# A change to a kernel

A Trainium2 kernel in raw Bass. Each change is traced through the code before it is run; then its result is given, and at the end why.

## The inputs

The reference program's inputs, by name, type and shape:

~~~text
x: float32 [3125, 256]
src: int32 [53125]
dst: int32 [53125]
L0_gnn_w: float32 [1]
L0_gnn_W1: float32 [64, 256]
L0_gnn_W2: float32 [32, 64]
L0_gnn_W3: float32 [256, 32]
L0_mix_Wq: float32 [256, 256]
L0_mix_Wkv: float32 [512, 256]
L0_mix_Wproj: float32 [256, 256]
L0_mix_bproj: float32 [256]
L0_ffn_router_w: float32 [8, 256]
L0_ffn_w1: float32 [8, 256, 256]
L0_ffn_b1: float32 [8, 256]
L0_ffn_w2: float32 [8, 256, 256]
L0_ffn_b2: float32 [8, 256]
~~~

## The kernel

This version passes the check below. Parts that the changes do not touch are left out, as marked.

~~~python
from contextlib import ExitStack
import concourse.bass as bass
import concourse.mybir as mybir
from concourse.alu_op_type import AluOpType as ALU
F32, F16, BF16 = mybir.dt.float32, mybir.dt.float16, mybir.dt.bfloat16
F32R = mybir.dt.float32r
I32, U32 = mybir.dt.int32, mybir.dt.uint32
ACT = mybir.ActivationFunctionType
AX_X = mybir.AxisListType.X
N, D = 3125, 256
NE = 53125
TP = 125
NT = N // TP
J = 5
G = NT // J
EC = NE // TP
P = 128
H1, H2 = 64, 32
NX = 8
HD = 32
NH = D // HD
EPS = 1e-5
MAGIC = 12582912.0
CA, CB = 3 * TP, 2 * TP
SPAN = [(0, CA), (CA, CA + CB)]
WR = J * TP + 1
SPAN_R = [(0, 314), (314, WR)]
W = 5
NG = N // W
NB = NG // TP
GT = TP // W
CODE = 16384
KW = 126
BLOCKS = [(0, 4), (4, 8), (8, 12), (12, 16), (16, 20), (20, 24), (24, 25)]
NBLK = len(BLOCKS)
TURNS = [(0, 7), (7, 13), (13, 19), (19, 25)]
NTURN = len(TURNS)
HALF_TILES = 12
CTX0 = 128
assert NG == NB * TP and GT * W == TP and NE % TP == 0
def build(nc, a, out):
    ztab = nc.dram_tensor("ztab", (N, 3 * H1), BF16, kind="Internal").ap()
    codes = nc.dram_tensor("codes", (NE, 1), F32, kind="Internal").ap()
    with ExitStack() as ctx:
        def sb(name, shape, dt=F32):
            return ctx.enter_context(nc.sbuf_tensor(name, shape, dt))
        def sem(name):
            return ctx.enter_context(nc.semaphore(name))
        bank = [ctx.enter_context(nc.psum_tensor(f"bank{i}", [P, 512], F32)) for i in range(8)]
        agg = bank[0:3]
        lg_ps = bank[3]
        m0, m1, h0, h1 = bank[4:8]
        y0, y1, spare = bank[0:3]
        chunk_ps = (m0, m1)
        turn_ps = (h0, h1)
        mix_ps = h1
        hbank = (m0, m1, h0)
        c0, c1 = h1, lg_ps
        yslot = [b[0:TP, 0:D] for b in (y0, y1)]
        by_token = [c0[0:TP, 0:D], c0[0:TP, D:2 * D], c1[0:TP, 0:D], c1[0:TP, D:2 * D], c0[0:TP, 0:D]]
        class Region:
            def __init__(self, name, words, rounded=False):
                with nc.sbuf_tensor(name, [P, words], F32) as first:
                    self.t, self.at, self.words = first, 0, words
                self.rounded = sb(name + "_r", [P, words], F32R)
            def restart(self):
                self.at = 0
                return self
            def take_rounded(self, rows, n):
                self.at += n
                assert self.at <= self.words
                return self.rounded[0:rows, self.at - n:self.at]
            def take(self, rows, n, dt=F32):
                words = n if dt in (F32, I32) else (n + 1) // 2
                v = self.t[0:rows, self.at:self.at + words]
                self.at += words
                assert self.at <= self.words
                return v if dt == F32 else v.bitcast(dt)[:, 0:n]
        xb = sb("xb", [TP, NT, D])
        r = Region("region_z", NT * H1 + NT * 3 * H1 // 2)
        z = r.take(TP, NT * H1).rearrange("p (t h) -> p t h", t=NT)
# ... lines 82 to 84 left out
        r = Region("region_q", NT * 2 * TP)
        qp_all = r.take(P, NT * 2 * TP).rearrange("p (t n) -> p t n", t=NT)
        r.restart()
        hT = r.take(P, 4 * J * TP).rearrange("p (s f n) -> p s f n", s=2, f=2)
        r = Region("region_a", GT * (KW + P) + NT * P + N + 1)
        koh = r.take(P, 2 * GT * KW, BF16).rearrange("p (s c n) -> p s c n", s=2, c=GT)
        loh = r.take(P, 2 * GT * P, BF16).rearrange("p (s c n) -> p s c n", s=2, c=GT)
        adj = r.take(P, 2 * NT * P, BF16).rearrange("p (s t n) -> p s t n", s=2, t=NT)
        adjT = r.take(P, 2 * N, BF16).rearrange("p (s n) -> p s n", s=2)
        r.restart()
        h1T = r.take(P, (HALF_TILES + 1) * TP)
        x2 = r.take(TP, J * D).rearrange("p (j d) -> p j d", j=J)
        tk = r.take(TP, J * D).rearrange("p (j d) -> p j d", j=J)
        acc = r.take(TP, J * D).rearrange("p (j d) -> p j d", j=J)
        t_hi = r.take_rounded(P, 2 * WR).rearrange("p (k n) -> p k n", k=2)
        t_lo = r.take_rounded(P, 2 * WR).rearrange("p (k n) -> p k n", k=2)
        combT = r.take(NX, J * TP)
        lgT = r.take(NX, J * TP)
        wide = r.take(TP, 2 * J * D).rearrange("p (s j d) -> p s j d", s=2, j=J)
        r.restart()
        spill_rows = r.take(TP, 3 * H1, BF16).rearrange("p (s h) -> p s h", s=3)
        spill_l = r.take(TP, TP, BF16)
        spill_t = r.take(TP, NT + 1, BF16)[:, 0:NT]
        spill_dst = r.take(TP, 1, I32)
        spill_rhs = r.take(TP, N + 1, BF16)[:, 0:N]
        r = Region("region_w1", NX * 2 * D)
        src = r.take(TP, EC, I32)
        gid = r.take(TP, EC)
        rnd = r.take(TP, EC)
        code = r.take(TP, EC)
        diag = r.take(TP, TP)
# ... lines 116 to 156 left out
        ident = sb("ident", [P, P])
# ... lines 158 to 177 left out
        start_i = sb("start_i", [TP, NB], I32)
        held = sb("held", [TP, 1])
        unheld = sb("unheld", [P, 1])
        spill = sb("spill", [P, 1], I32)
        keys = sb("keys", [P, NG, 2], BF16)
        locs = sb("locs", [P, NG, 2], BF16)
        zr = sb("zr", [TP, J, H1])
        mout = sb("mout", [P, 2, D])
        mctx = sb("mctx", [P, 2, P])
        ksum = sb("ksum", [P, 2])
        ksum_of = sb("ksum_of", [P, 2, NH])
        den = sb("den", [TP, 2, NT * NH])
        qn = sb("qn", [P, 2, 2 * TP])
        stats2 = sb("stats2", [TP, J, 6])
        mv2 = sb("mv2", [TP, J, 2])
        std2 = sb("std2", [TP, J])
        rstd2 = sb("rstd2", [TP, J])
        shift2 = sb("shift2", [TP, J])
        lg = sb("lg", [TP, J, NX])
        top = sb("top", [TP, J, NX])
        top_at = sb("top_at", [TP, J, NX], U32)
        top_atf = sb("top_atf", [TP, J, NX])
        ex = sb("ex", [TP, J, NX])
        exs = sb("exs", [TP, J])
        pw = sb("pw", [TP, J, 2])
# ... lines 203 to 212 left out
        t1_ready, t1_copied, zq_ready, z_copied, q_read, kv_ready, k_read, v_read = map(sem, (
            "t1_ready", "t1_copied", "zq_ready", "z_copied", "q_read", "kv_ready", "k_read", "v_read"))
        k_done, qp_done, ctx_used, ctx_ready, ctx_masked, mout_ready, mout_done = map(sem, (
            "k_done", "qp_done", "ctx_used", "ctx_ready", "ctx_masked", "mout_ready", "mout_done"))
        zstep, zparts_done, ztab_stored = map(sem, ("zstep", "zparts_done", "ztab_stored"))
# ... lines 218 to 223 left out
        pad_zeroed, wident_done, koh_done, loh_done, chunk_ready, adj_done = map(sem, (
            "pad_zeroed", "wident_done", "koh_done", "loh_done", "chunk_ready", "adj_done"))
        turn_ready, adjT_act, adjT_dve, summed, agg_ready = map(sem, (
            "turn_ready", "adjT_act", "adjT_dve", "summed", "agg_ready"))
        den_ready, den_inv, widened, den_spread, qn_done, mix_ready, mix_added = map(sem, (
            "den_ready", "den_inv", "widened", "den_spread", "qn_done", "mix_ready", "mix_added"))
# ... lines 230 to 240 left out
        def column(tile):
            return (tile % HALF_TILES) * TP if tile < 2 * HALF_TILES else HALF_TILES * TP
        def rows_of(tile):
            half = tile // HALF_TILES if tile < 2 * HALF_TILES else 0
            return half * H1, (half + 1) * H1
        def block_out(i):
            if i == NBLK - 1:
                return lg_ps[0:H1, 0:TP]
            half = i // 3
            return agg[i % 3][half * H1:(half + 1) * H1, 0:4 * TP]
        def turned_tiles(n, w):
            return turn_ps[n % 2][:].bitcast(BF16)[:, 0:w * P].rearrange("p (t n) -> p t n", t=w)
        block = ctx.enter_context(nc.Block())
        @block.sync
        def _(sp):
            sp.sem_inc(stored, 16)
            def load_x(g):
                rows = a["x"].rearrange("(g t p) d -> g p t d", p=TP, g=G)[g]
                sp.dma_start(xb[0:112, g * J:(g + 1) * J, :], rows[0:112]).then_inc(x_in[g], 16)
                sp.dma_start(xb[112:TP, g * J:(g + 1) * J, :], rows[112:TP]).then_inc(x_in[g], 16)
            load_x(0)
            sp.dma_start(src, a["src"].rearrange("(p c) -> p c", p=TP)).then_inc(edges_in, 16)
# ... lines 263 to 266 left out
            for g in range(1, G):
                load_x(g)
            sp.dma_start(wself[:], a["w"].rearrange("(a b) -> a b", a=1).to_broadcast([TP, 1])).then_inc(gnn_in, 16)
            sp.dma_start(w2g[0:H1, :], a["W2T"]).then_inc(gnn_in, 16)
            sp.dma_start(w2g[H1:2 * H1, :], a["W2T"]).then_inc(gnn_in, 16)
            sp.dma_start(w3g[:], a["W3T"]).then_inc(gnn_in, 16)
            sp.dma_start(bp[:], a["bp"].rearrange("(a d) -> a d", a=1).to_broadcast([TP, D])).then_inc(mix_in, 16)
            sp.dma_start(wp[:], a["WpT"].rearrange("(k p) h -> p k h", p=P)).then_inc(mix_in, 16)
            sp.wait_ge(codes_done, 1)
# ... lines 276 to 294 left out
        def _(pool):
            nc.gpsimd.memset(epsc[:], EPS).then_inc(eps_set, 1)
            nc.gpsimd.memset(ident[:], 0.0).then_inc(pool_step, 1)
            nc.gpsimd.memset(same_head[:], 1.0).then_inc(pool_step, 1)
            nc.gpsimd.memset(ones[:], 1.0)
            nc.gpsimd.memset(zeros[:], 0.0)
            pool.wait_ge(pool_step, 2)
            nc.gpsimd.affine_select(out=ident[:], in_=ident[:], compare_op=ALU.not_equal, fill=1.0, base=0,
                                    pattern=[[-1, P]], channel_multiplier=1).then_inc(pool_set, 1)
# ... lines 304 to 312 left out
            nc.gpsimd.affine_select(out=blocks, in_=blocks, compare_op=ALU.is_ge, fill=0.0, base=0,
                                    pattern=[[-HD, P // HD], [0, HD]], channel_multiplier=1).then_inc(pool_step, 1)
            pool.wait_ge(pool_step, 3)
            nc.gpsimd.affine_select(out=blocks, in_=blocks, compare_op=ALU.is_ge, fill=0.0, base=HD - 1,
                                    pattern=[[HD, P // HD], [0, HD]], channel_multiplier=-1)
            pool.wait_ge(pool_set, 1)
            nc.gpsimd.tensor_copy(ident16[:], ident[:]).then_inc(pool_set, 1)
            for s in range(2):
                last = nc.gpsimd.memset(adj[:, s, :, TP:P], 0.0)
            last.then_inc(pad_zeroed, 1)
            def keep(t):
                pool.wait_ge(xn_done, t + 1)
                nc.gpsimd.tensor_tensor(xb[:, t, :], xb[:, t, :], xn[:, t % 2, :], ALU.add).then_inc(xn_added, 1)
            def split_z(g):
                here = slice(g * J, (g + 1) * J)
                pool.wait_ge(z_copied, (g + 1) * J)
                nc.gpsimd.tensor_copy(zparts[:, here, 0, :], z[:, here, :]).then_inc(zstep, 1)
                pool.wait_ge(zstep, g * 3 + 1)
                nc.gpsimd.tensor_tensor(zr[:], z[:, here, :], zparts[:, here, 0, :], ALU.subtract).then_inc(zstep, 1)
                pool.wait_ge(zstep, g * 3 + 2)
                nc.gpsimd.tensor_copy(zparts[:, here, 1, :], zr[:]).then_inc(zstep, 1)
                pool.wait_ge(zstep, g * 3 + 3)
                nc.gpsimd.tensor_tensor(zparts[:, here, 2, :], zr[:], zparts[:, here, 1, :],
                                        ALU.subtract).then_inc(zparts_done, 1)
            def add_bias(g):
                here = xb[:, g * J:(g + 1) * J, :]
                pool.wait_ge(mix_in, 32)
                pool.wait_ge(xn_added, (g + 1) * J)
                nc.gpsimd.tensor_tensor(here, here, bp[:].rearrange("p (a d) -> p a d", a=1).to_broadcast([TP, J, D]),
                                        ALU.add).then_inc(bp_added, 1)
            for t in range(NT):
                keep(t)
                if t == 3:
                    pool.wait_ge(row_done, 1)
                    for b in range(NB):
                        nc.gpsimd.indirect_dma_start(
                            dst_rows[:, b, :], None, a["dst"].rearrange("(p c) -> p c", p=TP),
                            bass.IndirectOffsetOnAxis(row_i[:, b:b + 1], 0)).then_inc(rows_in[b], 16)
                if t == 6:
                    pool.wait_ge(start_done, 1)
                    pool.wait_ge(codes_stored, 16)
                    for b in range(NB):
                        nc.gpsimd.indirect_dma_start(
                            win[:, b, :], None, codes,
                            bass.IndirectOffsetOnAxis(start_i[:, b:b + 1], 0)).then_inc(wins_landed[b], 16)
                if t % J == J - 1 and t // J >= 1:
                    split_z(t // J - 1)
                    add_bias(t // J - 1)
            split_z(G - 1)
            add_bias(G - 1)
            pool.wait_ge(ztab_stored, 16)
            pool.wait_ge(spill_known, 1)
            with pool.If(pool.value_load(spill[0:1, 0:1], min_val=0, max_val=1) > 0):
                pool.wait_ge(summed, NT)
                pool.sem_inc(spill_summed, 1)
                with pool.Fori(0, EC) as c:
                    pool.wait_ge(spill_summed, c + 1)
                    nc.gpsimd.tensor_copy(spill_dst, dst[:, bass.ds(c, 1)]).then_inc(spill_copied, 1)
                    pool.wait_ge(spill_copied, c + 1)
                    pool.sem_inc(passed, 1)
                    nc.gpsimd.indirect_dma_start(
                        spill_rows.rearrange("p s h -> p (s h)"), None, ztab,
                        bass.IndirectOffsetOnAxis(spill_dst, 0)).then_inc(spill_landed, 16)
                pool.wait_ge(spill_summed, EC + 1)
            for b in range(NB):
                pool.wait_ge(rows_in[b], 16)
                pool.wait_ge(wins_landed[b], 16)
        @block.scalar
        def _(act):
            act.wait_ge(eps_set, 1)
            act.wait_ge(stats_done, 1)
            nc.scalar.activation(std[:, 0:J], mv[:, 0:J, 1], ACT.Sqrt, bias=epsc[:]).then_inc(std_done, 1)
            def copy_transposed(t):
                act.wait_ge(t1_ready, t + 1)
                if t >= 2:
                    act.wait_ge(kv_ready, t - 1)
                nc.scalar.copy(xnT[:, t % 2, :, :], (m0, m1)[t % 2][:, 0:CB].rearrange("p (k n) -> p k n", k=2)
                               ).then_inc(t1_copied, 1)
            def z_q_and_k(t):
                s = t % 2
                act.wait_ge(zq_ready, t + 1)
                nc.scalar.copy(z[:, t, :], (h0, h1)[s][0:TP, 0:H1]).then_inc(z_copied, 1)
                if t >= 2:
                    act.wait_ge(qp_done, t - 1)
                nc.scalar.activation(eq[:, s, :], (h0, h1)[s][:, P:P + CB], ACT.Exp)
                nc.scalar.activation(rq[:, s, :], (h0, h1)[s][:, P:P + CB], ACT.Relu).then_inc(q_read, 1)
                act.wait_ge(kv_ready, t + 1)
                if t >= 2:
                    act.wait_ge(k_done, t - 1)
                nc.scalar.activation(ek[:, s, :], (y0, y1)[s][0:TP, 0:D], ACT.Exp)
                nc.scalar.activation(rk[:, s, :], (y0, y1)[s][0:TP, 0:D], ACT.Relu).then_inc(k_read, 1)
            copy_transposed(0)
            for t in range(NT):
                if t == 2:
                    act.wait_ge(stats_done, 2)
                    nc.scalar.activation(std[:, J:NT], mv[:, J:NT, 1], ACT.Sqrt, bias=epsc[:]).then_inc(std_done, 1)
                if t + 1 < NT:
                    copy_transposed(t + 1)
                z_q_and_k(t)
            def store_chunks(n):
                t, i = divmod(n, NBLK)
                lo, hi = BLOCKS[i]
                act.wait_ge(chunk_ready, n + 1)
                if t >= 2 and i == 0:
                    act.wait_ge(turn_ready, NTURN * (t - 1))
                if n == 0:
                    act.wait_ge(pad_zeroed, 1)
                w = hi - lo
                to = adj[:, t % 2, :, 0:TP].rearrange("p t (c u) -> p c t u", u=W)[:, lo:hi, :, :]
                nc.scalar.copy(to, chunk_ps[n % 2][:, 0:w * TP].rearrange("p (c t u) -> p c t u", c=w, t=NT)
                               ).then_inc(adj_done, 1)
            def store_turned(n):
                t, i = divmod(n, NTURN)
                lo, hi = TURNS[i]
                act.wait_ge(turn_ready, n + 1)
                if t >= 2:
                    act.wait_ge(summed, t - 1)
                nc.scalar.copy(adjT[:, t % 2, lo * TP:hi * TP].rearrange("p (t n) -> p t n", t=hi - lo),
                               turned_tiles(n, hi - lo)[:, :, 0:TP]).then_inc(adjT_act, 1)
            for t in range(-1, NT):
                if t == 0:
                    act.wait_ge(mout_ready, 1)
                    nc.scalar.copy(mout[:].rearrange("p c d -> p (c d)"), mix_ps[:]).then_inc(mout_done, 1)
                for i in range(NBLK):
                    if t + 1 < NT:
                        store_chunks(NBLK * (t + 1) + i)
                    if t >= 0 and i in (1, 4):
                        store_turned(NTURN * t + i // 2)
                if 1 <= t <= NX:
                    if t == 1:
                        act.wait_ge(w1_in, 16)
                        act.wait_ge(ffn_in, 48)
                        nc.scalar.copy(rw_hi[:], rw[:]).then_inc(w1_hi_done, 1)
                    nc.scalar.copy(w1_hi_all[:, t - 1, :, :], w1[:, t - 1, :, :]).then_inc(w1_hi_done, 1)
            def widen(g):
                if g >= 2:
                    act.wait_ge(den_spread, (g - 1) * J)
                heads = den[:, 1, g * J * NH:(g + 1) * J * NH].rearrange("p (n a) -> p n a", a=1)
                nc.scalar.copy(wide[:, g % 2, :, :].rearrange("p j (h a) -> p (j h) a", a=HD),
                               heads.to_broadcast([TP, J * NH, HD])).then_inc(widened, 1)
            act.wait_ge(agg_ready, 1)
            act.wait_ge(den_inv, 1)
            widen(0)
            widen(1)
            for j in range(3):
                nc.scalar.activation(h1T[:, j * 4 * TP:(j + 1) * 4 * TP], agg[j][:, 0:4 * TP], ACT.Relu
                                     ).then_inc(h1_done, 1)
                if j == 0:
                    nc.scalar.activation(h1T[0:H1, 3 * 4 * TP:3 * 4 * TP + TP], lg_ps[0:H1, 0:TP], ACT.Relu
                                         ).then_inc(h1_done, 1)
            for g in range(2, G):
                widen(g)
            for n in range(0, NBLK, 2):
                lo, hi = BLOCKS[n]
                act.wait_ge(g2_ready, n + 1)
                nc.scalar.activation(h2T[:, lo * TP:hi * TP], (m0, m1)[0][0:H2, 0:(hi - lo) * TP], ACT.Relu
                                     ).then_inc(h2_act, 1)
            def token_scale(g):
                act.wait_ge(var2_done, g + 1)
                nc.scalar.activation(std2[:], mv2[:, :, 1], ACT.Sqrt, bias=epsc[:]).then_inc(std2_done, 1)
            def copy_tokens(g):
                for k, (pa, pb) in enumerate(((c0, c1), (y0, y1))):
                    act.wait_ge(t3_ready, g * 2 + (k + 1))
                    for (lo, hi), ps in zip(SPAN, (pa, pb)):
                        nc.scalar.copy(t_hi[:, k, lo:hi], ps[:, 0:hi - lo]).then_inc(t_hi_done, 1)
            token_scale(0)
            copy_tokens(0)
            def group(i, following):
                def gelu(e, halves=range(2)):
                    act.wait_ge(y_ready, J + i * (NX * J) + (max(e, 1) - 1) * J)
                    for f in halves:
                        for v, (lo, hi) in enumerate(SPAN_R):
                            n, hi = 4 * e + 2 * f + v, min(hi, J * TP)
                            act.wait_ge(h_ready, i * (4 * NX) + (n + 1))
                            nc.scalar.activation(hT[:, e % 2, f, lo:hi], hbank[n % 3][:, 0:hi - lo], ACT.Gelu,
                                                 bias=b1[:, e, f:f + 1]).then_inc(h_done, 1)
                act.wait_ge(lgT_ready, i + 1)
                for (lo, hi), ps in zip(SPAN_R, (c0, c1)):
                    hi = min(hi, J * TP)
                    last = nc.scalar.copy(lgT[:, lo:hi], ps[0:NX, 0:hi - lo])
                last.then_inc(lgT_done, 1)
                gelu(0, [0])
                act.wait_ge(top_done, i + 1)
                nc.scalar.activation(ex[:], ex[:], ACT.Exp).then_inc(ex_done, 1)
                gelu(0, [1])
                gelu(1)
                act.wait_ge(ct_ready, i + 1)
                nc.scalar.copy(combT[:, 0:CA], c0[0:NX, 0:CA])
                nc.scalar.copy(combT[:, CA:CA + CB], c1[0:NX, 0:CB]).then_inc(ct_done, 1)
                for e in range(2, NX):
                    gelu(e)
# ... lines 504 to 509 left out
        def _(dve):
            step = [0]
            def link(ins):
                step[0] += 1
                ins.then_inc(dve_step, 1)
                dve.wait_ge(dve_step, step[0])
            def moments(t0, t1, first):
                for t in range(t0, t1):
                    if t % J == 0:
                        dve.wait_ge(x_in[t // J], 32)
                    last = nc.vector.bn_stats(stats[:, t, :], xb[:, t, :])
                link(last)
                for t in range(first, t1):
                    last = nc.vector.bn_aggr(mv[:, t, :], stats[:, t, :])
                return last
            def shifts(t0, t1, n):
                dve.wait_ge(std_done, n)
                link(nc.vector.reciprocal(rstd[:, t0:t1], std[:, t0:t1]))
                nc.vector.scalar_tensor_tensor(shift[:, t0:t1], mv[:, t0:t1, 0], -1.0, rstd[:, t0:t1], ALU.mult,
                                               ALU.mult).then_inc(shift_done, 1)
                dve.wait_ge(shift_done, n)
            def normalize(t):
                if t >= 2:
                    dve.wait_ge(t1_ready, t - 1)
                    dve.wait_ge(xn_added, t - 1)
                nc.vector.tensor_scalar(xn[:, t % 2, :], xb[:, t, :], rstd[:, t:t + 1], shift[:, t:t + 1],
                                        ALU.mult, ALU.add).then_inc(xn_done, 1)
            def values(t):
                s = t % 2
                dve.wait_ge(kv_ready, t + 1)
                dve.wait_ge(k_read, t + 1)
                if t >= 2:
                    dve.wait_ge(ctx_used, t - 1)
                nc.vector.tensor_copy(vb[:, s, :], (y0, y1)[s][0:TP, D:2 * D]).then_inc(v_read, 1)
            def queries(t):
                s = t % 2
                dve.wait_ge(q_read, t + 1)
                nc.vector.scalar_tensor_tensor(qp_all[:, t, :], eq[:, s, :], 1.0, rq[:, s, :], ALU.min, ALU.add
                                               ).then_inc(qp_done, 1)
            def keys_of(t):
                s = t % 2
                dve.wait_ge(k_read, t + 1)
                nc.vector.scalar_tensor_tensor(kb[:, s, :], ek[:, s, :], 1.0, rk[:, s, :], ALU.min, ALU.add
                                               ).then_inc(k_done, 1)
            def make_codes():
# ... lines 555 to 564 left out
                dve.wait_ge(pool_set, 1)
                nc.vector.tensor_scalar(diag, ident[0:TP, 0:TP], gid[:, 0:1], None, ALU.mult).then_inc(diag_done, 1)
            def find_rows():
                dve.wait_ge(iotas_set, 1)
                nc.vector.tensor_scalar(group_code[:], group_of[:], float(CODE), None, ALU.mult)
                dve.wait_ge(first_ready, 1)
                first = spare[0:TP, 0:TP].rearrange("p (a n) -> p a n", a=1).to_broadcast([TP, NB, TP])
                link(nc.vector.tensor_tensor(
                    cmpf, first, group_of[:].rearrange("p (b a) -> p b a", a=1).to_broadcast([TP, NB, TP]), ALU.is_lt))
                link(nc.vector.tensor_reduce(ahead[:], cmpf, AX_X, ALU.add))
                link(nc.vector.tensor_scalar(row_f[:], ahead[:], -1.0, 0.0, ALU.add, ALU.max))
                nc.vector.tensor_copy(row_i[:], row_f[:]).then_inc(row_done, 1)
            def find_starts():
                for b in range(NB):
                    dve.wait_ge(rows_in[b], 16)
                    last = nc.vector.tensor_scalar(below[:, b, :], dst_rows[:, b, :], group_dst[:, b:b + 1], None,
                                                   ALU.is_lt)
                link(last)
                link(nc.vector.tensor_reduce(ahead[:], below, AX_X, ALU.add))
                link(nc.vector.scalar_tensor_tensor(start_f[:], row_f[:], float(EC), ahead[:], ALU.mult, ALU.add))
                nc.vector.tensor_scalar(start_i[:], start_f[:], float(NE - P), None, ALU.min).then_inc(start_done, 1)
            def read_windows():
                for b in range(NB):
# ... lines 588 to 614 left out
            def columns(v, t, n):
                return v[:, t * GT:(t + 1) * GT, :].rearrange("p c (a u) -> p c a u", a=1).to_broadcast(
                    [P, GT, n // 2, 2])
            def counting(n):
                return iota16[:, 0:n].rearrange("p (a m u) -> p a m u", a=1, u=2).to_broadcast([P, GT, n // 2, 2])
            def key_onehots(t):
                if t >= 2:
                    dve.wait_ge(chunk_ready, NBLK * (t - 1))
                nc.vector.tensor_tensor(koh[:, t % 2, :, :].rearrange("p c (m u) -> p c m u", u=2), counting(KW),
                                        columns(keys, t, KW), ALU.is_equal).then_inc(koh_done, 1)
            def local_onehots(t):
                if t >= 2:
                    dve.wait_ge(chunk_ready, NBLK * (t - 1))
                nc.vector.tensor_tensor(loh[:, t % 2, :, :].rearrange("p c (m u) -> p c m u", u=2), counting(P),
                                        columns(locs, t, P), ALU.is_equal).then_inc(loh_done, 1)
# ... lines 630 to 668 left out
            for c in range(2):
                nc.vector.tensor_tensor(mctx[:, c, :], lg_ps[:, CTX0 + c * P:CTX0 + (c + 1) * P], same_head[:], ALU.mult)
            nc.vector.memset(ksum_of[:], 0.0)
            link(nc.vector.tensor_copy(ksum[:], lg_ps[:, CTX0 + 2 * P:CTX0 + 2 * P + 2]))
            for c in range(2):
                heads = slice(c * NH // 2, (c + 1) * NH // 2)
                last = nc.vector.tensor_scalar(ksum_of[:, c, heads],
                                               same_head[:].rearrange("p (h a) -> p h a", a=HD)[:, :, 0],
                                               ksum[:, c:c + 1], None, ALU.mult)
            last.then_inc(ctx_masked, 1)
            dve.wait_ge(bp_added, G)
            def store_turned(n):
                t, i = divmod(n, NTURN)
                lo, hi = TURNS[i]
                dve.wait_ge(turn_ready, n + 1)
                if t >= 2:
                    dve.wait_ge(summed, t - 1)
                nc.vector.tensor_copy(adjT[:, t % 2, lo * TP:hi * TP].rearrange("p (t n) -> p t n", t=hi - lo),
                                      turned_tiles(n, hi - lo)[:, :, 0:TP]).then_inc(adjT_dve, 1)
            def invert():
                dve.wait_ge(den_ready, 1)
                link(nc.vector.tensor_scalar(den[:, 0, :], mix_ps[0:TP, 0:NT * NH], 1e-6, None, ALU.max))
                nc.vector.reciprocal(den[:, 1, :], den[:, 0, :]).then_inc(den_inv, 1)
            def divide(t):
                dve.wait_ge(den_spread, t + 1)
                if t >= 2:
                    dve.wait_ge(mix_ready, t - 1)
                nc.vector.tensor_tensor(qn[:, t % 2, :], turn_ps[t % 2][:, 0:CB], qp_all[:, t, :],
                                        ALU.mult).then_inc(qn_done, 1)
            def mix_add(t):
                dve.wait_ge(mix_ready, t + 1)
                nc.vector.tensor_tensor(xb[:, t, :], xb[:, t, :], chunk_ps[t % 2][0:TP, 0:D], ALU.add
                                        ).then_inc(mix_added, 1)
            for t in range(NT):
                if t + 2 < NT:
                    key_onehots(t + 2)
                store_turned(NTURN * t + 1)
                if t + 2 < NT:
                    local_onehots(t + 2)
                store_turned(NTURN * t + 3)
                if 2 <= t <= NX + 1:
                    e = t - 2
                    if e == 0:
                        dve.wait_ge(w1_hi_done, 1)
                        nc.vector.tensor_tensor(rw_lo[:], rw[:], rw_hi[:].bitcast(F32), ALU.subtract)
                    dve.wait_ge(w1_hi_done, e + 2)
                    nc.vector.tensor_tensor(w1_lo[:, e, :, :], w1[:, e, :, :], w1_hi_all[:, e, :, :].bitcast(F32),
                                            ALU.subtract).then_inc(w1_lo_done, 1)
            with dve.If(dve.value_load(spill[0:1, 0:1], min_val=0, max_val=1) > 0):
                dve.wait_ge(summed, NT)
                with dve.Fori(0, EC) as c:
                    dve.wait_ge(spill_landed, c * 16 + 16)
                    dve.sem_inc(passed, 1)
                    nc.vector.tensor_scalar(spill_l, iota16[0:TP, 0:TP], local[:, bass.ds(c, 1)], None, ALU.is_equal)
                    nc.vector.tensor_scalar(spill_t, iota16[0:TP, 0:NT], tile_of[:, bass.ds(c, 1)], None,
                                            ALU.is_equal).then_inc(spill_step, 1)
                    dve.wait_ge(spill_step, c + 1)
                    nc.vector.tensor_tensor(
                        spill_rhs.rearrange("p (t l) -> p t l", t=NT),
                        spill_l.rearrange("p (a l) -> p a l", a=1).to_broadcast([TP, NT, TP]),
                        spill_t.rearrange("p (t a) -> p t a", a=1).to_broadcast([TP, NT, TP]), ALU.mult
                    ).then_inc(spill_ready, 1)
                dve.wait_ge(spill_summed, EC)
            dve.sem_inc(values_free, 1)
            invert()
            divide(0)
            for t in range(NT):
                if t + 1 < NT:
                    divide(t + 1)
                mix_add(t)
            for n in range(1, NBLK, 2):
                lo, hi = BLOCKS[n]
                dve.wait_ge(g2_ready, n + 1)
                nc.vector.tensor_scalar(h2T[:, lo * TP:hi * TP], (m0, m1)[1][0:H2, 0:(hi - lo) * TP], 0.0, None,
                                        ALU.max).then_inc(h2_dve, 1)
            def chain(ins):
                link(ins)
            def add_graph(g, tiles):
                for j in tiles:
                    dve.wait_ge(g3_ready, g * J + (2, 2, 4, 4, 5)[j])
                    nc.vector.scalar_tensor_tensor(x2[:, j, :], by_token[j], 0.0, xb[:, g * J + j, :],
                                                   ALU.max, ALU.add).then_inc(x2_done, 1)
                for j in tiles:
                    dve.wait_ge(x2_done, g * J + (j + 1))
                    nc.vector.bn_stats(stats2[:, j, :], x2[:, j, :]).then_inc(stats2_done, 1)
            def variance(g):
                dve.wait_ge(stats2_done, g * J + J)
                for j in range(J):
                    last = nc.vector.bn_aggr(mv2[:, j, :], stats2[:, j, :])
                last.then_inc(var2_done, 1)
            def normalize_tokens(g):
                dve.wait_ge(std2_done, g + 1)
                chain(nc.vector.reciprocal(rstd2[:], std2[:]))
                chain(nc.vector.scalar_tensor_tensor(shift2[:], mv2[:, :, 0], -1.0, rstd2[:], ALU.mult, ALU.mult))
                for j in range(J):
                    last = nc.vector.tensor_scalar(tk[:, j, :], x2[:, j, :], rstd2[:, j:j + 1], shift2[:, j:j + 1],
                                                   ALU.mult, ALU.add)
                last.then_inc(tk_done, 1)
            def low_tokens(g):
                for k, (pa, pb) in enumerate(((c0, c1), (y0, y1))):
                    for v, ((lo, hi), ps) in enumerate(zip(SPAN, (pa, pb))):
                        dve.wait_ge(t_hi_done, g * 4 + (k * 2 + v + 1))
                        last = nc.vector.tensor_tensor(t_lo[:, k, lo:hi], ps[:, 0:hi - lo],
                                                       t_hi[:, k, lo:hi].bitcast(F32), ALU.subtract)
                last.then_inc(t_lo_done, 1)
# ... lines 774 to 818 left out
                def add_expert(e, tiles):
                    for j in tiles:
                        q = e * J + j
                        dve.wait_ge(y_ready, i * (NX * J) + (q + J + 1))
                        if e == 1:
                            dve.wait_ge(acc_set, i * J + (j + 1))
                        if e > 1:
                            dve.wait_ge(y_read, i * (NX * J) + (q - J + 3))
                        nc.vector.scalar_tensor_tensor(acc[:, j, :], yslot[q % 2], comb[:, j, e:e + 1], acc[:, j, :],
                                                       ALU.mult, ALU.add).then_inc(y_read, 1)
# ... lines 829 to 851 left out
        def _(pe):
            def zero(ps, start):
                w = ps.shape[-1]
                return nc.tensor.matmul(ps, zeros[:, 0:ps.shape[0]], zeros[:, 0:w], start=start, stop=not start,
                                        skip_group_check=True)
            nctx = 2 * P + 2
            pe.wait_ge(pool_set, 1)
            def transpose(t):
                pe.wait_ge(xn_done, t + 1)
                if t >= 2:
                    pe.wait_ge(t1_copied, t - 1)
                for k in range(2):
                    last = nc.tensor.transpose((m0, m1)[t % 2][:, k * TP:(k + 1) * TP],
                                               xn[:, t % 2, k * P:(k + 1) * P], ident[0:TP, 0:TP])
                last.then_inc(t1_ready, 1)
# ... lines 867 to 906 left out
            for t in range(NT):
# ... lines 908 to 925 left out
                if t == 12:
                    pe.wait_ge(keys_done, 1)
                    nc.tensor.transpose(spare[:, 0:TP], value[:, 4, :], ident[0:TP, 0:TP]).then_inc(turned, 1)
            context(NT - 1)
            zero(lg_ps[:, CTX0:CTX0 + nctx], False).then_inc(ctx_ready, 1)
            def count_chunks(n):
                t, i = divmod(n, NBLK)
                lo, hi = BLOCKS[i]
                if i == 0:
                    pe.wait_ge(koh_done, t + 1)
                    pe.wait_ge(loh_done, t + 1)
                if n >= 2:
                    pe.wait_ge(adj_done, n - 1)
                for c in range(lo, hi):
                    last = nc.tensor.matmul(chunk_ps[n % 2][:, (c - lo) * TP:(c - lo + 1) * TP], loh[:, t % 2, c, :],
                                            koh[:, t % 2, c, 0:TP], start=True, stop=True)
                last.then_inc(chunk_ready, 1)
            def turn(n):
                t, i = divmod(n, NTURN)
                lo, hi = TURNS[i]
                if i == 0:
                    pe.wait_ge(adj_done, NBLK * (t + 1))
                if n == 1:
                    pe.wait_ge(mout_done, 1)
                if n >= 2:
                    if n % 2 == 0:
                        pe.wait_ge(adjT_act, n // 2)
                    else:
                        pe.wait_ge(adjT_dve, n // 2)
                for k in range(lo, hi):
                    last = nc.tensor.transpose(turned_tiles(n, hi - lo)[:, k - lo, :], adj[:, t % 2, k, :], ident16[:])
                last.then_inc(turn_ready, 1)
            def add_up(t, i):
                if i == 0:
                    pe.wait_ge(adjT_act, NTURN // 2 * (t + 1))
                    pe.wait_ge(adjT_dve, NTURN // 2 * (t + 1))
                last = None
                for part in range(3):
                    for b in ((i, i + 3) if i < 3 else (NBLK - 1,)):
                        lo, hi = BLOCKS[b]
                        last = nc.tensor.matmul(block_out(b), zparts[:, t, part, :], adjT[0:TP, t % 2, lo * TP:hi * TP],
                                                start=False, stop=False, skip_group_check=True)
                if i == 3:
                    first, end = rows_of(t)
                    to = agg[(t % HALF_TILES) // 4][first:end, (t % 4) * TP:(t % 4 + 1) * TP] if t < NT - 1 else \
                        lg_ps[0:H1, 0:TP]
                    last = nc.tensor.matmul(to, z[:, t, :], wident[:], start=False, stop=False, skip_group_check=True)
                    last.then_inc(summed, 1)
            pe.wait_ge(pool_set, 2)
            pe.wait_ge(k_read, NT)
            pe.wait_ge(v_read, NT)
            pe.wait_ge(keys_done, 2)
            for ps in agg:
                zero(ps[:], True)
            pe.wait_ge(z_copied, NT)
            pe.wait_ge(q_read, NT)
            pe.wait_ge(zparts_done, G)
            pe.wait_ge(wident_done, 1)
            for t in range(-1, NT + 1):
                if t == 0:
                    pe.wait_ge(mix_in, 32)
                    pe.wait_ge(ctx_masked, 1)
                    for c in range(2):
                        last = nc.tensor.matmul(mix_ps[:, c * D:(c + 1) * D], mctx[:, c, :], wp[:, c, :],
                                                start=True, stop=True)
                    last.then_inc(mout_ready, 1)
                for i in range(NBLK):
                    if t + 1 < NT:
                        count_chunks(NBLK * (t + 1) + i)
                    if 0 <= t < NT and i in (0, 2, 4, 5):
                        turn(NTURN * t + (i + 1) // 2)
                    if t >= 1 and i < 4:
                        add_up(t - 1, i)
            with pe.If(pe.value_load(spill[0:1, 0:1], min_val=0, max_val=1) > 0):
                with pe.Fori(0, EC) as c:
                    pe.wait_ge(spill_ready, c + 1)
                    for part in range(3):
                        for b, (lo, hi) in enumerate(BLOCKS):
                            last = nc.tensor.matmul(block_out(b), spill_rows[:, part, :], spill_rhs[:, lo * TP:hi * TP],
                                                    start=False, stop=False, skip_group_check=True)
                    last.then_inc(spill_summed, 1)
            for ps in agg:
                zero(ps[:, 0:4 * TP], False)
            zero(lg_ps[:, 0:TP], False).then_inc(agg_ready, 1)
            for t in range(NT):
                for c in range(2):
                    last = nc.tensor.matmul(mix_ps[0:TP, t * NH:(t + 1) * NH], qp_all[:, t, c * TP:(c + 1) * TP],
                                            ksum_of[:, c, :], start=(c == 0), stop=(c == 1))
            last.then_inc(den_ready, 1)
            def spread(t):
                pe.wait_ge(widened, t // J + 1)
                if t == 1:
                    pe.wait_ge(den_inv, 1)
                if t >= 2:
                    pe.wait_ge(qn_done, t - 1)
                for c in range(2):
                    last = nc.tensor.transpose(turn_ps[t % 2][:, c * TP:(c + 1) * TP], wide[:, t // J % 2, t % J, c * P:(c + 1) * P],
                                               ident[0:TP, 0:TP])
                last.then_inc(den_spread, 1)
            def attend(t):
                pe.wait_ge(qn_done, t + 1)
                if t >= 2:
                    pe.wait_ge(mix_added, t - 1)
                for c in range(2):
                    last = nc.tensor.matmul(chunk_ps[t % 2][0:TP, 0:D], qn[:, t % 2, c * TP:(c + 1) * TP], mout[:, c, :],
                                            start=(c == 0), stop=(c == 1))
                last.then_inc(mix_ready, 1)
            pe.wait_ge(adj_done, NBLK * NT)
            spread(0)
            for t in range(NT):
                if t + 1 < NT:
                    spread(t + 1)
                attend(t)
            pe.wait_ge(mix_added, NT)
            for n, (lo, hi) in enumerate(BLOCKS):
                half = (n // 3) * H1 if n < NBLK - 1 else 0
                at = (n % 3) * 4 * TP if n < NBLK - 1 else 3 * 4 * TP
                pe.wait_ge(h1_done, 4)
                if n >= 2:
                    if n % 2 == 0:
                        pe.wait_ge(h2_act, n // 2)
                    else:
                        pe.wait_ge(h2_dve, n // 2)
                nc.tensor.matmul((m0, m1)[n % 2][0:H2, 0:(hi - lo) * TP], w2g[half:half + H1, :],
                                 h1T[half:half + H1, at:at + (hi - lo) * TP], start=True, stop=True
                                 ).then_inc(g2_ready, 1)
            def graph3(g, tiles):
                pe.wait_ge(h2_act, 4)
                pe.wait_ge(h2_dve, 3)
                for j in tiles:
                    if j == 4:
                        pe.wait_ge(x2_done, g * J + 2)
                    nc.tensor.matmul(by_token[j], h2T[:, (g * J + j) * TP:(g * J + j + 1) * TP], w3g[:],
                                     start=True, stop=True).then_inc(g3_ready, 1)
            def transpose_tokens(g):
                pe.wait_ge(tk_done, g + 1)
                for k, (pa, pb) in enumerate(((c0, c1), (y0, y1))):
                    if k == 1:
                        pe.wait_ge(y_read, g * (NX * J) + 2)
                    for j in range(J):
                        ps = pa[:, j * TP:(j + 1) * TP] if j < 3 else pb[:, (j - 3) * TP:(j - 2) * TP]
                        last = nc.tensor.transpose(ps, tk[:, j, k * P:(k + 1) * P], ident[0:TP, 0:TP])
                    last.then_inc(t3_ready, 1)
# ... lines 1069 to 1077 left out
                def product(ps, hi_lo, lo, hi):
                    steps = [(k, w, t) for k in range(2) for w, t in ((0, t_hi), (0, t_lo), (1, t_hi))]
                    for n, (k, w, t) in enumerate(steps):
                        last = nc.tensor.matmul(ps, hi_lo[w][:, k, :], t[:, k, lo:hi],
                                                start=(n == 0), stop=(n == len(steps) - 1))
                    return last
# ... lines 1084 to 1087 left out
                def first_layer(e, halves=range(2)):
                    for f in halves:
                        parts = [w[:, e, :, f * P:(f + 1) * P] for w in (w1_hi_all, w1_lo)]
                        for v, (lo, hi) in enumerate(SPAN_R):
                            n = 4 * e + 2 * f + v
                            pe.wait_ge(h_done, i * (4 * NX) + max(n + 1, 3))
                            product(hbank[n % 3][:, 0:hi - lo], parts, lo, hi).then_inc(h_ready, 1)
                def second_layer(e, tiles=range(J)):
                    pe.wait_ge(h_done, i * (4 * NX) + (4 * e + 7))
                    for j in tiles:
                        q = e * J + j
                        pe.wait_ge(y_read, i * (NX * J) + (q + 1))
                        for f in range(2):
                            last = nc.tensor.matmul(yslot[q % 2], hT[:, e % 2, f, j * TP:(j + 1) * TP],
                                                    w2[:, e, f, :], start=(f == 0), stop=(f == 1))
                        last.then_inc(y_ready, 1)
# ... lines 1104 to 1139 left out
def kernel(**inputs):
# ... lines 1141 to 1154 left out
    a = {k: nc.dram_tensor(f"in_{k}", v.shape, mybir.dt.from_np(v.dtype), kind="ExternalInput").ap()
         for k, v in arrays.items()}
    out = nc.dram_tensor("out", (N, D), F32, kind="ExternalOutput").ap()
# ... lines 1158 to 1161 left out
~~~

## The check

Each version is built for the chip and then run in the instruction-level simulator with its race detector on. The run must end, and the outputs must be finite and agree with the reference within bounds. A version can fail by a data race, a semaphore race, a deadlock, NaN or inf, wrong values, a read of memory that it has not written, or a refusal by the build. The simulator fills memory that was never written with NaN and refuses most reads of bytes that still belong to an earlier tile.

## Change 1, to the kernel above

~~~diff
--- before.py
+++ after.py
@@ -53,7 +53,7 @@
         y0, y1, spare = bank[0:3]
         chunk_ps = (m0, m1)
         turn_ps = (h0, h1)
-        mix_ps = h1
+        spread_ps, mix_ps = h0, h1
         hbank = (m0, m1, h0)
         c0, c1 = h1, lg_ps
         yslot = [b[0:TP, 0:D] for b in (y0, y1)]
@@ -100,7 +100,6 @@
         t_lo = r.take_rounded(P, 2 * WR).rearrange("p (k n) -> p k n", k=2)
         combT = r.take(NX, J * TP)
         lgT = r.take(NX, J * TP)
-        wide = r.take(TP, 2 * J * D).rearrange("p (s j d) -> p s j d", s=2, j=J)
         r.restart()
         spill_rows = r.take(TP, 3 * H1, BF16).rearrange("p (s h) -> p s h", s=3)
         spill_l = r.take(TP, TP, BF16)
@@ -187,6 +186,7 @@
         ksum = sb("ksum", [P, 2])
         ksum_of = sb("ksum_of", [P, 2, NH])
         den = sb("den", [TP, 2, NT * NH])
+        wide = sb("wide", [TP, 2, D])
         qn = sb("qn", [P, 2, 2 * TP])
         stats2 = sb("stats2", [TP, J, 6])
         mv2 = sb("mv2", [TP, J, 2])
@@ -360,6 +360,13 @@
                     add_bias(t // J - 1)
             split_z(G - 1)
             add_bias(G - 1)
+            pool.wait_ge(den_inv, 1)
+            for t in range(NT):
+                if t >= 2:
+                    pool.wait_ge(den_spread, t - 1)
+                heads = den[:, 1, t * NH:(t + 1) * NH].rearrange("p (h a) -> p h a", a=1)
+                nc.gpsimd.tensor_copy(wide[:, t % 2, :].rearrange("p (h a) -> p h a", a=HD),
+                                      heads.to_broadcast([TP, NH, HD])).then_inc(widened, 1)
             pool.wait_ge(ztab_stored, 16)
             pool.wait_ge(spill_known, 1)
             with pool.If(pool.value_load(spill[0:1, 0:1], min_val=0, max_val=1) > 0):
@@ -444,24 +451,13 @@
                         act.wait_ge(ffn_in, 48)
                         nc.scalar.copy(rw_hi[:], rw[:]).then_inc(w1_hi_done, 1)
                     nc.scalar.copy(w1_hi_all[:, t - 1, :, :], w1[:, t - 1, :, :]).then_inc(w1_hi_done, 1)
-            def widen(g):
-                if g >= 2:
-                    act.wait_ge(den_spread, (g - 1) * J)
-                heads = den[:, 1, g * J * NH:(g + 1) * J * NH].rearrange("p (n a) -> p n a", a=1)
-                nc.scalar.copy(wide[:, g % 2, :, :].rearrange("p j (h a) -> p (j h) a", a=HD),
-                               heads.to_broadcast([TP, J * NH, HD])).then_inc(widened, 1)
             act.wait_ge(agg_ready, 1)
-            act.wait_ge(den_inv, 1)
-            widen(0)
-            widen(1)
             for j in range(3):
                 nc.scalar.activation(h1T[:, j * 4 * TP:(j + 1) * 4 * TP], agg[j][:, 0:4 * TP], ACT.Relu
                                      ).then_inc(h1_done, 1)
                 if j == 0:
                     nc.scalar.activation(h1T[0:H1, 3 * 4 * TP:3 * 4 * TP + TP], lg_ps[0:H1, 0:TP], ACT.Relu
                                          ).then_inc(h1_done, 1)
-            for g in range(2, G):
-                widen(g)
             for n in range(0, NBLK, 2):
                 lo, hi = BLOCKS[n]
                 act.wait_ge(g2_ready, n + 1)
@@ -693,12 +689,13 @@
                 dve.wait_ge(den_spread, t + 1)
                 if t >= 2:
                     dve.wait_ge(mix_ready, t - 1)
-                nc.vector.tensor_tensor(qn[:, t % 2, :], turn_ps[t % 2][:, 0:CB], qp_all[:, t, :],
+                nc.vector.tensor_tensor(qn[:, t % 2, :], spread_ps[:, 0:CB], qp_all[:, t, :],
                                         ALU.mult).then_inc(qn_done, 1)
             def mix_add(t):
                 dve.wait_ge(mix_ready, t + 1)
-                nc.vector.tensor_tensor(xb[:, t, :], xb[:, t, :], chunk_ps[t % 2][0:TP, 0:D], ALU.add
+                nc.vector.tensor_tensor(xb[:, t, :], xb[:, t, :], mix_ps[0:TP, 0:D], ALU.add
                                         ).then_inc(mix_added, 1)
+            invert()
             for t in range(NT):
                 if t + 2 < NT:
                     key_onehots(t + 2)
@@ -706,6 +703,9 @@
                 if t + 2 < NT:
                     local_onehots(t + 2)
                 store_turned(NTURN * t + 3)
+                divide(t)
+                if t >= 1:
+                    mix_add(t - 1)
                 if 2 <= t <= NX + 1:
                     e = t - 2
                     if e == 0:
@@ -730,12 +730,7 @@
                     ).then_inc(spill_ready, 1)
                 dve.wait_ge(spill_summed, EC)
             dve.sem_inc(values_free, 1)
-            invert()
-            divide(0)
-            for t in range(NT):
-                if t + 1 < NT:
-                    divide(t + 1)
-                mix_add(t)
+            mix_add(NT - 1)
             for n in range(1, NBLK, 2):
                 lo, hi = BLOCKS[n]
                 dve.wait_ge(g2_ready, n + 1)
@@ -946,7 +941,11 @@
                 if i == 0:
                     pe.wait_ge(adj_done, NBLK * (t + 1))
                 if n == 1:
-                    pe.wait_ge(mout_done, 1)
+                    pe.wait_ge(den_inv, 1)
+                if t >= 1 and i == 0:
+                    pe.wait_ge(qn_done, t)
+                if t >= 2 and i == 1:
+                    pe.wait_ge(mix_added, t - 1)
                 if n >= 2:
                     if n % 2 == 0:
                         pe.wait_ge(adjT_act, n // 2)
@@ -971,6 +970,29 @@
                         lg_ps[0:H1, 0:TP]
                     last = nc.tensor.matmul(to, z[:, t, :], wident[:], start=False, stop=False, skip_group_check=True)
                     last.then_inc(summed, 1)
+            def denominators():
+                pe.wait_ge(mout_done, 1)
+                for t in range(NT):
+                    for c in range(2):
+                        last = nc.tensor.matmul(mix_ps[0:TP, t * NH:(t + 1) * NH], qp_all[:, t, c * TP:(c + 1) * TP],
+                                                ksum_of[:, c, :], start=(c == 0), stop=(c == 1))
+                last.then_inc(den_ready, 1)
+            def spread(t):
+                pe.wait_ge(widened, t + 1)
+                pe.wait_ge(adjT_act, NTURN // 2 * (t + 1))
+                for c in range(2):
+                    last = nc.tensor.transpose(spread_ps[:, c * TP:(c + 1) * TP], wide[:, t % 2, c * P:(c + 1) * P],
+                                               ident[0:TP, 0:TP])
+                last.then_inc(den_spread, 1)
+            def attend(t):
+                pe.wait_ge(qn_done, t + 1)
+                if t == NT - 1:
+                    pe.wait_ge(mix_added, t)
+                pe.wait_ge(adjT_dve, NTURN // 2 * min(t + 2, NT))
+                for c in range(2):
+                    last = nc.tensor.matmul(mix_ps[0:TP, 0:D], qn[:, t % 2, c * TP:(c + 1) * TP], mout[:, c, :],
+                                            start=(c == 0), stop=(c == 1))
+                last.then_inc(mix_ready, 1)
             pe.wait_ge(pool_set, 2)
             pe.wait_ge(k_read, NT)
             pe.wait_ge(v_read, NT)
@@ -989,13 +1011,18 @@
                         last = nc.tensor.matmul(mix_ps[:, c * D:(c + 1) * D], mctx[:, c, :], wp[:, c, :],
                                                 start=True, stop=True)
                     last.then_inc(mout_ready, 1)
+                    denominators()
                 for i in range(NBLK):
                     if t + 1 < NT:
                         count_chunks(NBLK * (t + 1) + i)
-                    if 0 <= t < NT and i in (0, 2, 4, 5):
-                        turn(NTURN * t + (i + 1) // 2)
+                    if 0 <= t < NT and i in (0, 1, 3, 4):
+                        turn(NTURN * t + (0, 1, 3, 4).index(i))
                     if t >= 1 and i < 4:
                         add_up(t - 1, i)
+                    if 0 <= t < NT and i == 5:
+                        spread(t)
+                    if t >= 1 and i == 6:
+                        attend(t - 1)
             with pe.If(pe.value_load(spill[0:1, 0:1], min_val=0, max_val=1) > 0):
                 with pe.Fori(0, EC) as c:
                     pe.wait_ge(spill_ready, c + 1)
@@ -1007,35 +1034,6 @@
             for ps in agg:
                 zero(ps[:, 0:4 * TP], False)
             zero(lg_ps[:, 0:TP], False).then_inc(agg_ready, 1)
-            for t in range(NT):
-                for c in range(2):
-                    last = nc.tensor.matmul(mix_ps[0:TP, t * NH:(t + 1) * NH], qp_all[:, t, c * TP:(c + 1) * TP],
-                                            ksum_of[:, c, :], start=(c == 0), stop=(c == 1))
-            last.then_inc(den_ready, 1)
-            def spread(t):
-                pe.wait_ge(widened, t // J + 1)
-                if t == 1:
-                    pe.wait_ge(den_inv, 1)
-                if t >= 2:
-                    pe.wait_ge(qn_done, t - 1)
-                for c in range(2):
-                    last = nc.tensor.transpose(turn_ps[t % 2][:, c * TP:(c + 1) * TP], wide[:, t // J % 2, t % J, c * P:(c + 1) * P],
-                                               ident[0:TP, 0:TP])
-                last.then_inc(den_spread, 1)
-            def attend(t):
-                pe.wait_ge(qn_done, t + 1)
-                if t >= 2:
-                    pe.wait_ge(mix_added, t - 1)
-                for c in range(2):
-                    last = nc.tensor.matmul(chunk_ps[t % 2][0:TP, 0:D], qn[:, t % 2, c * TP:(c + 1) * TP], mout[:, c, :],
-                                            start=(c == 0), stop=(c == 1))
-                last.then_inc(mix_ready, 1)
-            pe.wait_ge(adj_done, NBLK * NT)
-            spread(0)
-            for t in range(NT):
-                if t + 1 < NT:
-                    spread(t + 1)
-                attend(t)
             pe.wait_ge(mix_added, NT)
             for n, (lo, hi) in enumerate(BLOCKS):
                 half = (n // 3) * H1 if n < NBLK - 1 else 0
~~~

### Trace

1. Hunks in diff order.
- Names: `spread_ps` = h0, `mix_ps` = h1.
- `wide` leaves region_a, where it was the last take, and becomes its own tensor [TP, 2, D].
- Pool: 25 copies into `wide[:, t % 2]`, with semaphores `den_inv`, `den_spread`, `widened`.
- ACT: `widen` and the `den_inv` wait go.
- DVE: `divide` reads h0 and `mix_add` reads h1. `invert()` moves before the tile loop, `divide(t)` and `mix_add(t-1)` into it, and `mix_add(NT - 1)` after the spill branch.
- PE `turn`: waits on `den_inv`, `qn_done`, `mix_added`.
- PE: `denominators`, `spread`, `attend` are redefined. Turns go to i = 0, 1, 3, 4, spread to i = 5, attend to i = 6.
- PE: the old tail goes, with its `adj_done` wait.

2. Space and layout. `wide` adds 2·256·4 = 2048 bytes per partition. Region_a keeps its declared 25·254 + 3200 + 3126 = 12676 words, and the takes before `wide` keep their offsets. The full total depends on left-out lines, so it cannot be formed; the growth is small.

3. Start of the new chain. At t = 0 PE writes all of h1 and raises `mout_ready`. ACT reaches its t = 0 after stores 0..6, whose chunks PE issued at t = -1, then copies h1 and raises `mout_done`. `denominators` waits `mout_done` 1 before overwriting columns 0..199 of h1, so the copy is safe. Each pair c = 0, 1 finishes before the next start clears the bank's bits. The Trainium skill's PSUM page says such a start clears bits and not data, so finished columns survive.

4. Inputs of `denominators`. Who orders `qp_all` and `ksum_of` before PE now? PE has waited `ctx_masked` 1, which the last DVE write of `ksum_of` raises. The `queries` calls are in left-out lines; the printed mask code comes after them if they sit in lines 630-668 or earlier, and `ctx_masked` is raised on the same strict FIFO engine, with a `link` wait in between. The early read has no visible gap.

5. Can `invert()` block the engine that PE needs? DVE waits `bp_added` 5; Pool raises the fifth in `add_bias(G - 1)`, before its new `den_inv` wait. DVE then waits `den_ready`, which needs only PE and ACT as in step 3. One-hots 0 and 1 must precede the loop, since it starts at `t + 2`. PE's first `count_chunks(7)` comes after `denominators`, so there is no cycle. `invert` reads h1, links, then raises `den_inv`; turn 1, the next writer of h1, waits for that. It also implies `mout_done`.

6. Bank h0. Turns 4t and 4t+2 are read by ACT. `spread(t)` waits `adjT_act` 2(t+1): at t = 0 value 2, at t = 12 value 26, at t = 24 value 50, each including the store of turn 4t+2. DVE reads the spread after `den_spread` t+1. The next writer, turn 4(t+1), waits `qn_done` t+1. Turn 4t+2 still waits `adjT_act` 2t+1. Every writer of h0 waits for the last reader.

7. Bank h1. Turns 4t+1 and 4t+3 are read by DVE. In iteration t, `attend(t-1)` waits `adjT_dve` 2·min(t+1, 25): for t = 1 that is 4, covering turns 1, 3, 5, 7; for t = 12 it is 26; for t = 25 it is 50. Could attend(t-1) overwrite the result of attend(t-2)? Turn 4t+1 lies between them and waits `mix_added` t-1, which is `mix_add(t-2)`. At t = 25 no turn is issued, and `if t == NT - 1: pe.wait_ge(mix_added, t)` supplies 24. At t = 1 no attend came before. The bank is ordered.

8. Double buffers. Pool's copy t waits `den_spread` t-1, so spread(t-2) has read that half of `wide`; PE waits `widened` t+1 before reading. `divide(t)` writes `qn[t % 2]` after `mix_ready` t-1, so attend(t-2) is complete. PE waits `qn_done` t+1 before reading. Pool reads SBUF `den` after `den_inv`; it touches no PSUM, and each Q7 core stays on its own partitions. The broadcast view [125, 8, 32] suits the destination.

9. Deadlock, middle trip t = 12.
- PE i = 0 needs one-hots of tile 13 (DVE trip 11), `adj_done` 91 (ACT trip 11) and `qn_done` 12 (trip 11).
- i = 1: turn 49 needs `mix_added` 11, from `mix_add(10)` in DVE trip 11, which needs attend(10), PE iteration 11.
- i = 3: turn 50 needs `adjT_act` 25, ACT's store of turn 48 at its i = 1, which needs chunk 92, already issued, and `summed` 11, from PE iteration 11.
- i = 4: turn 51 needs `adjT_dve` 25, DVE's store of turn 49.
- i = 5: spread needs `adjT_act` 26. ACT stores turn 50 after chunk offset 4, issued at i = 4. It also needs `widened` 13, whose copy needs `den_spread` 11.
- i = 6: attend(11) needs `adjT_dve` 26, DVE's store of turn 51, which precedes `divide(12)`.
- DVE's `divide(12)` needs the spread of i = 5, and `mix_add(11)` the attend of i = 6.
Every wait points backwards.

10. The changed turn slots against `add_up`. In iteration t, `add_up(t-1, 0)` waits 2t of each adjT semaphore, and these stores belong to tile t-1. ACT's and DVE's stores for tile t wait `summed` t-1, giving the other adjT slot. The slot shift does not reorder turns, as the index list gives 0, 1, 2, 3.

11. Last trip and spill. PE's iteration 25 needs `qn_done` 25 and `mix_added` 24, both raised in DVE's loop before its branch. `mix_add(24)` waits `mix_ready` 25, issued before PE's branch. Pool finishes `wide` after `den_spread` 23, then enters its branch. DVE raises `values_free` before `mix_add(24)`. No printed line waits for it, and before the change it also preceded all the divides, so the late reader set has only shrunk.

12. Removed `pe.wait_ge(adj_done, NBLK * NT)`. It guarded m0 and m1. Turn 96 already waits `adj_done` 175, and the g2 matmuls also wait `h1_done` 4 from ACT. On DVE, `mix_added` 25 follows every divide, so h0 and h1 are free for graph3 and the experts. ACT's removed waits guarded only `den` and `wide`; h1T overlays koh, and `agg_ready` comes after all its reads. ACT's copies of `w1` keep their counts.

13. Weighing. No fault was found on the printed lines. The riskiest new access is attend's write into h1, shared with the turned tiles; `pe.wait_ge(adjT_dve, NTURN // 2 * min(t + 2, NT))` closes it on one side and the `mix_added` wait at turn i = 1 on the other. What remains open is left-out code and the 2 KiB of space. The forecast is that it passes.

Verdict before the run: it passes the check (chance of passing: 87 in 100).

### Result

The version passed the check. It also gave the right result on a Trainium2 chip.

## Why change 1 passed

A near version failed with a data race:

~~~text
PsumBankConflict: PSUM bank conflict (core 0): PE WRITE(bank7) and the earlier DVE READ(bank7) both use PSUM bank 7, partitions 0-31, and nothing orders them: the earlier instruction is DVE instruction #358 and engine PE is only synchronized with DVE instructions through #357.
Prior Instruction I-2460 : DVE TensorTensor wait:S[mix_ready]>=24 out=[dt.float32@xb_set+5888:[[6400, 125], [1, 256]]] in=[dt.float32@xb_set+5888:[[6400, 125], [1, 256]], dt.float32@bank7_set:[[512, 125], [1, 256]]] op=AluOpType.add  update:S[mix_added]++1
[cut]
~~~

From that version to this one:

~~~diff
--- before.py
+++ after.py
@@ -987,4 +987,6 @@
             def attend(t):
                 pe.wait_ge(qn_done, t + 1)
+                if t == NT - 1:
+                    pe.wait_ge(mix_added, t)
                 pe.wait_ge(adjT_dve, NTURN // 2 * min(t + 2, NT))
                 for c in range(2):
~~~

Bank h1, which is bank 7, now carries turned tiles and every attention result. `attend(t)` overwrites `mix_ps` while `mix_add(t - 1)` may still read it. For attends 1 to 23, the odd turn issued between two attends waits `mix_added`, and the later attend follows it on PE.

PE's iteration 25 issues no turn, so `attend(24)` has no such cover. Its other waits fall short: `qn_done` 25 comes from `divide(24)`, which DVE issues just before `mix_add(23)`, and `adjT_dve` 50 comes earlier still. The added `if t == NT - 1: pe.wait_ge(mix_added, t)` demands 24, raised by `mix_add(23)`.

The near version lacked those two lines. Its message names a DVE TensorTensor waiting `mix_ready` 24, which is `mix_add(23)`, as instruction #358, with PE synchronized only through #357, by program order `divide(24)`. The message does not print the PE write; it is likely `attend(24)`.

The deciding rule, in the message and the PSUM page, is that two engines must not use one bank and quadrant at once, so the last read must be ordered before the next write. The near version on a chip: not run.

The trace in hindsight. The forecast was right. Step 7 decided it: it asked whether one attend could overwrite the previous result, found the turn's wait for middle trips, saw that t = 25 issues no turn, and named the supplied value 24. Step 13 names only the turn's wait on the reader side; for `attend(24)` the line quoted in step 7 does that work. Step 4 rested on the left-out `queries` calls, step 11 left open whether left-out lines wait for `values_free`, and step 2 rested on a space total that could not be formed. The build and both passing runs settle the space and show no fault from the early `qp_all` read or from `values_free`.

To carry over. When a pipeline stage moves into a loop and its PSUM reuse is ordered by a wait on another stage's instruction, check the drain trip, where that instruction is no longer issued. If its other waits fall short, as here, the last write then needs a wait of its own that covers the previous reader.
